# A change to a kernel

A Trainium2 kernel in raw Bass. Each change is traced through the code before it is run; then its result is given, and at the end why.

## The inputs

The reference program's inputs, by name, type and shape:

~~~text
x: float32 [16, 512, 128]
adj: float32 [16, 512, 512]
L0_gnn_w_se: float32 [3, 128]
L0_gnn_b_se: float32 [3]
L0_gnn_conv1_w: float32 [128, 128, 1]
L0_gnn_bn1_g: float32 [128]
L0_gnn_bn1_b: float32 [128]
L0_gnn_bn1_m: float32 [128]
L0_gnn_bn1_v: float32 [128]
L0_gnn_conv2_w: float32 [128, 128, 17]
L0_gnn_bn2_g: float32 [128]
L0_gnn_bn2_b: float32 [128]
L0_gnn_bn2_m: float32 [128]
L0_gnn_bn2_v: float32 [128]
L0_gnn_w_msg: float32 [128, 128]
L0_gnn_b_msg: float32 [128]
L0_gnn_w_ih: float32 [384, 256]
L0_gnn_b_ih: float32 [384]
L0_gnn_w_hh: float32 [384, 128]
L0_gnn_b_hh: float32 [384]
L1_gnn_W: float32 [128, 128]
L1_gnn_bW: float32 [128]
L1_gnn_wai: float32 [1, 128]
L1_gnn_bai: float32 [1]
L1_gnn_waj: float32 [1, 128]
L1_gnn_baj: float32 [1]
~~~

## The kernel

This version passes the check below. Parts that the changes do not touch are left out, as marked.

~~~python
import concourse.bass as bass
from concourse import mybir
from contextlib import ExitStack
F32 = mybir.dt.float32
F32R = mybir.dt.float32r
ALU = mybir.AluOpType
ACT = mybir.ActivationFunctionType
class Turn:
    def __init__(self, parity, before, prev, now, loaded, stored, layer0=True, layer1=True,
                 final=True, first0=False, first1=False):
        self.parity = parity
        self.now = now
        self.prev = prev
        self.before = before
        self.loaded = loaded
        self.stored = stored
        self.layer0, self.layer1, self.final = layer0, layer1, final
        self.first0 = first0
        self.first1 = first1
def resnorm_kernel(nc, x, adj, w_se, b_se, conv1_w, bn1_g, bn1_b, bn1_m, bn1_v, conv2_w, bn2_g,
                   bn2_b, bn2_m, bn2_v, w_msg, b_msg, w_ih, b_ih, w_hh, b_hh, W, bW, wai, bai,
                   waj, baj, out):
    G, N, D = x.shape
    P = 128
    C = N // P
    TAPS = conv2_w.shape[2]
    PAD = TAPS // 2
    SE = w_se.shape[0]
    AUG = D + 4
    KU = 4 * SE + 4
    VOFF = 32
    EPS = 1e-5
    ALPHA = 0.2
    SINK = -1e9
    MASKED = -9e15 / ALPHA
    ctx = ExitStack()
    with ctx:
        def sb(name, shape, dt=F32):
            return ctx.enter_context(nc.sbuf_tensor(name, shape, dt))
        def sem(name):
            return ctx.enter_context(nc.semaphore(name))
# ... lines 42 to 50 left out
        EVEN, ODD = TAPS // 2 + 1, TAPS // 2
# ... lines 52 to 57 left out
        NW = 1 + ODD + TAPS + 9
# ... lines 59 to 61 left out
        IH_CONV, IH_MSG, HH = CONV2 + TAPS, CONV2 + TAPS + 3, CONV2 + TAPS + 6
# ... lines 63 to 83 left out
        HALF = N // 2
        HW = HALF + PAD
# ... lines 86 to 95 left out
        U, V = sb("U", [KU, N], F32R), sb("V", [KU, N], F32R)
        E = sb("E", [P, 2, N])
        AT = sb("AT", [P, 2, N])
# ... lines 99 to 114 left out
        AJ, AI = D, D + 1
# ... lines 116 to 122 left out
        stats2, mv2 = sb("stats2", [P, C, 6]), sb("mv2", [P, C, 2])
        var_eps2, rstd2 = sb("var_eps2", [P, C]), sb("rstd2", [P, C])
        out_sb = sb("out_sb", [P, C, D])
        bank = [ctx.enter_context(nc.psum_tensor(f"bank{k}", [P, N], F32)) for k in range(8)]
        B_CONV = B_R = bank[0]
        B_Z, B_IN, B_HN = bank[1], bank[2], bank[3]
        B_A, B_B = bank[4], bank[5]
        B_C, B_D = bank[6], bank[7]
        def chunk(ap, c, width=P):
            return ap[:, c * width:(c + 1) * width]
        y2_row = y2[:].rearrange("p c d -> p (c d)")
        P_BANKS = (B_R, B_B, B_IN, B_D)
        def pair(b):
            return b[:, 0:2 * AUG].rearrange("p (c f) -> p c f", c=2)
# ... lines 137 to 142 left out
        x_loaded, adj_loaded, out_free = sem("x_loaded"), sem("adj_loaded"), sem("out_free")
# ... lines 144 to 162 left out
        def column(v):
            return v.rearrange("(p a) -> p a", a=1)
        def row_everywhere(v):
            return v.rearrange("(a n) -> a n", a=1).to_broadcast([P, v.shape[0]])
        def run_turns(eng, turn):
            turn(Turn(0, None, None, 1, 16, None, layer1=False, final=False, first0=True))
            turn(Turn(1, None, 1, 2, 32, None, final=False, first1=True))
            regs = {}
            for name in ("gm1", "g0", "g1", "g2", "s0", "s1", "s2", "s3"):
                regs[name] = eng.alloc_register(name)
            with eng.Fori(2, G, 2) as g:
                for k, name in enumerate(("gm1", "g0", "g1", "g2")):
                    eng.reg_add(regs[name], g, k - 1)
                for k in range(4):
                    eng.reg_mul(regs[f"s{k}"], regs[("gm1", "g0", "g1", "g2")[k]], 16)
                v = {name: eng.snap(r, min_val=1) for name, r in regs.items()}
                turn(Turn(0, v["gm1"], v["g0"], v["g1"], v["s2"], v["s0"]))
                turn(Turn(1, v["g0"], v["g1"], v["g2"], v["s3"], v["s1"]))
            turn(Turn(G % 2, G - 1, G, None, None, 16 * (G - 1), layer0=False))
            turn(Turn((G + 1) % 2, G, None, None, None, 16 * G, layer0=False, layer1=False))
        block = ctx.enter_context(nc.Block())
        @block.sync
        def _(sp):
# ... lines 186 to 192 left out
            sp.dma_start(raw_W, W).then_inc(weights_loaded, 16)
            sp.dma_start(adj_in[:], adj_dram[0]).then_inc(adj_loaded, 16)
            def load_x(g, here):
                sp.wait_ge(s["xT_mm"], here)
                sp.dma_start(x_in[:], x_dram[g]).then_inc(x_loaded, 16)
            def load_adj(g, here):
                sp.wait_ge(s["adjT_mm3"], here)
                sp.wait_ge(s["no_edge_done"], here)
                sp.dma_start(adj_in[:], adj_dram[g]).then_inc(adj_loaded, 16)
            def store(g, here):
                sp.wait_ge(s["out_done"], here)
                sp.dma_start(out_dram[g], out_sb[:]).then_inc(out_free, 16)
# ... lines 205 to 250 left out
                def x_times():
                    pool.wait_ge(s["tz3_done"], t.prev)
                    if not t.first1:
                        pool.wait_ge(s["y_done"], t.before)
                    pool.tensor_tensor(x_part[:], tz3[:], xT[:, 1 - par, :], ALU.mult).then_inc(s["x_part_done"], 1)
                def distance_columns():
                    def u_view(a):
                        return uv[:, :, 2 * SE * a:2 * SE * (a + 1)].rearrange("p c (b k) -> p c b k", b=2)
                    def v_view(a):
                        return uv[:, :, VOFF:VOFF + 4 * SE].rearrange("p c (b a k) -> p c b a k", b=2, a=2)[:, :, :, a, :]
                    sv = msg_raw[:, :, D:D + SE]
                    def twice(ap):
                        return ap.rearrange("p c (b k) -> p c b k", b=1).to_broadcast([P, C, 2, SE])
# ... lines 264 to 294 left out
                def AT_low(c):
                    pool.wait_ge(s[f"ATh_done{c}"], t.now)
                    if not t.first0:
                        pool.wait_ge(s["nmp_mm"], t.prev)
                    pool.tensor_tensor(ATl[:, c, :], AT[:, c % 2, :], ATh[:, c, :].bitcast(F32),
                                       ALU.subtract).then_inc(s[f"ATl_done{c}"], 1)
                def layer_norm_power():
                    pool.wait_ge(s["var_done"], t.prev)
                    pool.tensor_tensor(rstd[:], var_eps[:], half_power[:], ALU.pow).then_inc(s["rstd_done"], 1)
                def message_low():
                    pool.wait_ge(s["msgh_done"], t.now)
                    if not t.first0:
                        pool.wait_ge(s["nmp_mm"], t.prev)
                    pool.tensor_tensor(msgl[:], msg[:], msgh[:].bitcast(F32), ALU.subtract).then_inc(s["msgl_done"], 1)
                def output_power():
                    pool.wait_ge(s["var2_done"], t.before)
                    pool.tensor_tensor(rstd2[:], var_eps2[:], half_power[:], ALU.pow).then_inc(s["rstd2_done"], 1)
                def z_low():
                    pool.wait_ge(s["zh_done"], t.prev)
                    if not t.first1:
                        pool.wait_ge(s["att_mm"], t.before)
                    pool.tensor_tensor(zl[:], z[:, :, 0:D], zh[:].bitcast(F32), ALU.subtract).then_inc(s["zl_done"], 1)
                def output():
                    pool.wait_ge(constants_ready, 1)
                    pool.wait_ge(s["rstd2_done"], t.before)
                    pool.wait_ge(out_free, t.stored)
                    for c in range(C):
                        last = pool.tensor_scalar(out_sb[:, c, :], y2[:, c, :], mv2[:, c, 0:1], rstd2[:, c:c + 1],
                                                 ALU.subtract, ALU.mult)
                    last.then_inc(s["out_done"], 1)
# ... lines 325 to 346 left out
        def _(act):
# ... lines 348 to 359 left out
            def turn(t):
                par = t.parity
                def exp_dist(c):
                    act.wait_ge(s[f"dist_mm{c}"], t.now)
                    if c >= 2:
                        act.wait_ge(s[f"AT_done{c - 2}"], t.now)
                    elif not t.first0:
                        act.wait_ge(s[f"AT_done{c + 2}"], t.prev)
                    act.activation(E[:, c % 2, :], B_A[:], ACT.Exp).then_inc(s[f"E_done{c}"], 1)
                def p_out(c):
                    act.wait_ge(s[f"pT_mm{c}"], t.before)
                    act.activation(pTh[:, :, c * P:(c + 1) * P],
                                   P_BANKS[c][:].rearrange("p (m n) -> p m n", m=C),
                                   ACT.Copy).then_inc(s[f"pTh_done{c}"], 1)
                def AT_high(c):
                    act.wait_ge(s[f"AT_done{c}"], t.now)
                    if not t.first0:
                        act.wait_ge(s["nmp_mm"], t.prev)
                    act.activation(ATh[:, c, :], AT[:, c % 2, :], ACT.Copy).then_inc(s[f"ATh_done{c}"], 1)
                def x_out():
# ... lines 380 to 386 left out
                    act.activation(xh[:], B_A[:], ACT.Copy).then_inc(s["xh_done"], 1)
                def hidden_n():
                    act.wait_ge(s["hn_mm"], t.now)
                    act.wait_ge(params_ready, 1)
                    if not t.first0:
                        act.wait_ge(s["q1_done"], t.prev)
                    act.activation(ghb[:], B_HN[:], ACT.Identity, bias=gru_half[:, 2:3],
                                   scale=0.5).then_inc(s["ghb_done"], 1)
                def r_gate():
                    act.wait_ge(s["gates_mm"], t.prev)
                    if not t.first1:
                        act.wait_ge(s["q1_done"], t.before)
                    act.activation(tr[:], B_R[:], ACT.Tanh, bias=gru_half[:, 0:1], scale=0.5).then_inc(s["tr_done"], 1)
                def z_gate():
# ... lines 401 to 404 left out
                    act.wait_ge(s["tz_done"], t.prev)
                    if not t.first1:
                        act.wait_ge(s["x_part_done"], t.before)
                    act.activation(tz3[:], tz[:], ACT.Identity, bias=three_col[:]).then_inc(s["tz3_done"], 1)
# ... lines 409 to 418 left out
                def h_odd_high():
                    act.wait_ge(s["h1_done"], t.now)
                    if t.first0:
                        act.wait_ge(constants_ready, 4)
                    else:
                        act.wait_ge(s["conv2_mm"], t.prev)
                    act.activation(hh[:, 0, PAD // 2:PAD // 2 + HALF], h1[:, 3:3 + N:2],
                                   ACT.Copy).then_inc(s["hho_done"], 1)
                def n_gate():
                    act.wait_ge(s["q2_done"], t.prev)
                    if not t.first1:
                        act.wait_ge(s["n_part_done"], t.before)
                    act.activation(nn[:], q2[:], ACT.Tanh, bias=gru_bi[:, 2:3]).then_inc(s["nn_done"], 1)
                def h_difference_high():
                    act.wait_ge(s["h_diff_done"], t.now)
                    if not t.first0:
                        act.wait_ge(s["conv2_mm"], t.prev)
                        act.wait_ge(s["hld_done"], t.prev)
                    act.activation(hh[:, 1:3, :], h_diff[:], ACT.Copy).then_inc(s["hhd_done"], 1)
                def message():
                    act.wait_ge(s["msg_raw1"], t.now)
                    if not t.first0:
                        act.wait_ge(s["msgl_done"], t.prev)
                    act.activation(msg[:], msg_raw[:, :, 0:D], ACT.Relu).then_inc(s["msg_done"], 1)
                    act.wait_ge(s["msg_done"], t.now)
                    if not t.first0:
                        act.wait_ge(s["nmp_mm"], t.prev)
                    act.activation(msgh[:], msg[:], ACT.Copy).then_inc(s["msgh_done"], 1)
                def attention_out():
                    act.wait_ge(s["att_mm"], t.before)
                    act.activation(oT[:], B_HN[:], ACT.Copy).then_inc(s["oT_done"], 1)
                def V_out():
                    act.wait_ge(s["uv_mm"], t.now)
                    if not t.first0:
                        act.wait_ge(s["dist_mm3"], t.prev)
                    act.activation(V[:], B_A[VOFF:VOFF + KU, :], ACT.Copy).then_inc(s["V_done"], 1)
                def x1_high():
                    act.wait_ge(s["x1T_mm"], t.prev)
                    if not t.first1:
                        act.wait_ge(s["z_mm1"], t.before)
                    act.activation(x1h[:], B_C[:], ACT.Copy).then_inc(s["x1h_done"], 1)
                def z_high():
                    act.wait_ge(s["z_done1"], t.prev)
                    if not t.first1:
                        act.wait_ge(s["att_mm"], t.before)
                        act.wait_ge(s["zl_done"], t.before)
                    act.activation(zh[:], z[:, :, 0:D], ACT.Copy).then_inc(s["zh_done"], 1)
                def small_slope(c):
                    act.wait_ge(s[f"ajm_done{c}"], t.prev)
                    if c == 0:
                        act.wait_ge(s["ai_small_done"], t.prev)
                    if not t.first1:
                        act.wait_ge(s[f"pT_mm{c}"], t.before)
                    act.activation(scores[:, c, :], ajm[:, c, :], ACT.Identity, bias=ai_small[:, c:c + 1],
                                   scale=ALPHA).then_inc(s[f"e_small{c}"], 1)
                def conv_relu():
                    act.wait_ge(s["conv_sum_done"], t.now)
                    if not t.first0:
                        act.wait_ge(s["xcl_done"], t.prev)
                    act.activation(xc[:], conv_sum[:], ACT.Relu, bias=bn_shift[:, 1:2]).then_inc(s["xc_done"], 1)
                def sink_exp():
                    act.wait_ge(s["sink_in_done"], t.prev)
                    if not t.first1:
                        act.wait_ge(s["den_done"], t.before)
                    act.activation(sink[:], sink_in[:], ACT.Exp).then_inc(s["sink_done"], 1)
                def exp_scores(c, when):
                    act.wait_ge(s[f"e_done{c}"], when)
                    act.activation(scores[:, c, :], scores[:, c, :], ACT.Exp, bias=neg_max[:, c:c + 1],
                                   accum_out=row_sum[:, c:c + 1]).then_inc(s[f"p_done{c}"], 1)
                def aggregate_high():
                    act.wait_ge(s["nmp_mm"], t.now)
                    if not t.first0:
                        act.wait_ge(s["gates_mm"], t.prev)
                    act.activation(xnh[:], B_A[:], ACT.Copy).then_inc(s["xnh_done"], 1)
                if t.layer0:
                    x_out()
                if t.layer1:
                    r_gate()
                if t.layer0:
                    h_out()
                    h_odd_high()
                if t.layer1:
                    z_gate()
                    n_gate()
                if t.layer0:
                    h_difference_high()
                if t.final:
                    p_out(0)
                    exp_scores(2, t.before)
                    exp_scores(3, t.before)
                if t.layer0:
                    message()
                if t.final:
                    p_out(1)
                if t.layer0:
                    V_out()
                if t.final:
                    p_out(2)
                    p_out(3)
                if t.layer0:
                    exp_dist(0)
                if t.layer1:
                    x1_high()
                if t.layer0:
                    exp_dist(1)
                    AT_high(0)
                    exp_dist(2)
                    AT_high(1)
                if t.final:
                    attention_out()
                if t.layer1:
                    z_high()
                if t.layer0:
                    exp_dist(3)
                    AT_high(2)
                if t.layer1:
                    small_slope(0)
                if t.layer0:
                    AT_high(3)
                if t.layer1:
                    small_slope(1)
                if t.layer0:
                    conv_relu()
                if t.layer1:
                    small_slope(2)
                    small_slope(3)
                if t.layer0:
                    aggregate_high()
                    hidden_n()
                if t.layer1:
                    sink_exp()
                    exp_scores(0, t.prev)
                    exp_scores(1, t.prev)
            act.wait_ge(params_loaded, 18 * 16)
            run_turns(act, turn)
        @block.vector
        def _(dve):
            bn4 = bn[:].rearrange("p (n k) -> p n k", n=2)
            dve.wait_ge(params_loaded, 18 * 16)
            dve.tensor_scalar(bn_tmp[:], bn4[:, :, 3], EPS, None, ALU.add).then_inc(setup_dve, 1)
            dve.memset(msg_bias[:, D + SE:AUG], 0.0).then_inc(out_free, 16)
            dve.memset(z_bias[:, D + 2:AUG], 0.0)
            dve.memset(aug_full[:], 0.0).then_inc(setup_dve, 1)
            dve.tensor_tensor(gru_half[:, 0:2], gru_bi[:, 0:2], gru_bh[:, 0:2], ALU.add)
            dve.tensor_copy(gru_half[:, 2:3], gru_bh[:, 2:3]).then_inc(setup_dve, 1)
            dve.wait_ge(setup_dve, 3)
            dve.tensor_scalar(gru_half[:], gru_half[:], 0.5, None, ALU.mult).then_inc(setup_dve, 1)
            dve.wait_ge(setup_pow, 1)
# ... lines 567 to 595 left out
            def by_parity(ap):
                return ap.rearrange("p (i e) -> p e i", e=2)
            def bias_pair(b):
                return b[:].rearrange("p (c f) -> p c f", c=1).to_broadcast([P, 2, AUG])
            def turn(t):
                par = t.parity
                def mask_AT(c):
                    dve.wait_ge(s[f"E_done{c}"], t.now)
                    dve.wait_ge(s[f"adjT_mm{c}"], t.now)
                    if c >= 2:
                        dve.wait_ge(s[f"ATh_done{c - 2}"], t.now)
                        dve.wait_ge(s[f"ATl_done{c - 2}"], t.now)
                    elif not t.first0:
                        dve.wait_ge(s[f"ATh_done{c + 2}"], t.prev)
                        dve.wait_ge(s[f"ATl_done{c + 2}"], t.prev)
                    dve.tensor_tensor(AT[:, c % 2, :], E[:, c % 2, :], (B_B, B_IN)[c % 2][:],
                                      ALU.mult).then_inc(s[f"AT_done{c}"], 1)
                def p_out(c):
                    dve.wait_ge(s[f"pT_mm{c}"], t.before)
                    dve.wait_ge(s[f"pTh_done{c}"], t.before)
                    here = pTh[:, :, c * P:(c + 1) * P]
                    dve.tensor_tensor(pTl[:, :, c * P:(c + 1) * P],
                                      P_BANKS[c][:].rearrange("p (m n) -> p m n", m=C), here.bitcast(F32),
                                      ALU.subtract).then_inc(s[f"pTl_done{c}"], 1)
                def x_low():
                    dve.wait_ge(s["xh_done"], t.now)
                    dve.wait_ge(s["xT_done"], t.now)
                    if not t.first0:
                        dve.wait_ge(s["xgates_mm"], t.prev)
                    dve.tensor_tensor(xl[:], xT[:, par, :], xh[:].bitcast(F32),
                                      ALU.subtract).then_inc(s["xl_done"], 1)
                def denominator():
                    if not t.layer1:
                        dve.wait_ge(s["out_done"], G - 1)
                    else:
                        dve.wait_ge(s["no_edge_done"], t.prev)
                    dve.wait_ge(s["sink_done"], t.before)
                    dve.wait_ge(s["p_done3"], t.before)
                    dve.tensor_tensor(den[:], row_sum[:], sink[:], ALU.add).then_inc(s["den_done"], 1)
                    dve.wait_ge(s["den_done"], t.before)
                    dve.reciprocal(rden[:], den[:]).then_inc(s["rden_done"], 1)
                def n_hidden():
                    dve.wait_ge(s["tr_done"], t.prev)
                    dve.wait_ge(s["ghb_done"], t.prev)
                    if not t.first1:
                        dve.wait_ge(s["q2_done"], t.before)
                    dve.scalar_tensor_tensor(out=q1[:], in0=tr[:], scalar=1.0, in1=ghb[:], op0=ALU.add,
                                             op1=ALU.mult).then_inc(s["q1_done"], 1)
                def n_sum():
                    dve.wait_ge(s["q1_done"], t.prev)
                    if not t.first1:
                        dve.wait_ge(s["nn_done"], t.before)
                    dve.tensor_tensor(q2[:], q1[:], B_IN[:], ALU.add).then_inc(s["q2_done"], 1)
                def h_odd_low():
                    body = slice(PAD // 2, PAD // 2 + HALF)
                    dve.wait_ge(s["hho_done"], t.now)
                    if not t.first0:
                        dve.wait_ge(s["conv2_mm"], t.prev)
                    dve.tensor_tensor(hl[:, 0, body], h1[:, 3:3 + N:2], hh[:, 0, body].bitcast(F32),
                                      ALU.subtract).then_inc(s["hlo_done"], 1)
                def n_times():
                    dve.wait_ge(s["nn_done"], t.prev)
                    dve.wait_ge(s["tz_done"], t.prev)
                    if not t.first1:
                        dve.wait_ge(s["y_done"], t.before)
                    dve.scalar_tensor_tensor(out=n_part[:], in0=tz[:], scalar=-1.0, in1=nn[:], op0=ALU.add,
                                             op1=ALU.mult).then_inc(s["n_part_done"], 1)
                def y_sum():
                    dve.wait_ge(s["n_part_done"], t.prev)
                    dve.wait_ge(s["x_part_done"], t.prev)
                    if not t.first1:
                        dve.wait_ge(s["yT_mm"], t.before)
                    dve.tensor_tensor(y[:], x_part[:], n_part[:], ALU.subtract).then_inc(s["y_done"], 1)
                def messages(k):
                    dve.wait_ge(s[f"msg_mm{k}"], t.now)
                    if not t.first0:
                        dve.wait_ge(s["msg_done"], t.prev)
                        dve.wait_ge(s["uv_sl"], t.prev)
                    dve.tensor_tensor(msg_raw[:, 2 * k:2 * k + 2, :], pair((B_A, B_B)[k]), bias_pair(msg_bias),
                                      ALU.add).then_inc(s[f"msg_raw{k}"], 1)
                def h_difference_low():
                    dve.wait_ge(s["hhd_done"], t.now)
                    if not t.first0:
                        dve.wait_ge(s["conv2_mm"], t.prev)
                    dve.tensor_tensor(hl[:, 1:3, :], h_diff[:], hh[:, 1:3, :].bitcast(F32),
                                      ALU.subtract).then_inc(s["hld_done"], 1)
                def U_out():
                    dve.wait_ge(s["uv_mm"], t.now)
                    if not t.first0:
                        dve.wait_ge(s["dist_mm3"], t.prev)
                    dve.tensor_copy(U[:], B_A[0:KU, :]).then_inc(s["U_done"], 1)
                def normalise():
                    dve.wait_ge(s["rstd_done"], t.prev)
                    for c in range(C):
                        last = dve.tensor_scalar(x1[:, 1 - par, c, :], chunk(B_C, c), mv[:, c, 0:1], rstd[:, c:c + 1],
                                                 ALU.subtract, ALU.mult)
                    last.then_inc(s["x1_done"], 1)
                def shared_sum():
                    dve.wait_ge(s["shared_mm"], t.now)
                    if not t.first0:
                        dve.wait_ge(s["conv_sum_done"], t.prev)
                    dve.scalar_tensor_tensor(
                        out=by_parity(x_shared[:]),
                        in0=B_Z[:, 0:HALF].rearrange("p (e i) -> p e i", e=1).to_broadcast([P, 2, HALF]),
                        scalar=bn_scale[:, 1:2], in1=by_parity(xT[:, par, :]), op0=ALU.mult,
                        op1=ALU.add).then_inc(s["x_shared_done"], 1)
                def second_sum():
                    dve.wait_ge(s["rden_done"], t.before)
                    dve.wait_ge(s["o_mm"], t.before)
                    for c in range(C):
                        last = dve.scalar_tensor_tensor(out=y2[:, c, :], in0=chunk(B_HN, c), scalar=rden[:, c:c + 1],
                                                        in1=x1[:, par, c, :], op0=ALU.mult, op1=ALU.add)
                    last.then_inc(s["y2_done"], 1)
                def x1_low():
                    dve.wait_ge(s["x1h_done"], t.prev)
                    if not t.first1:
                        dve.wait_ge(s["z_mm1"], t.before)
                    dve.tensor_tensor(x1l[:], B_C[:], x1h[:].bitcast(F32), ALU.subtract).then_inc(s["x1l_done"], 1)
                def z_sum():
                    for k, b in enumerate((B_C, B_D)):
                        dve.wait_ge(s[f"z_mm{k}"], t.prev)
                        if not t.first1:
                            dve.wait_ge(s["zl_done"], t.before)
                            dve.wait_ge(s["zh_done"], t.before)
# ... lines 720 to 723 left out
                    dve.wait_ge(s["z_done1"], t.prev)
                    if not t.first1:
                        dve.wait_ge(s["e_small3"], t.before)
                    dve.tensor_scalar(ai_small[:], z[:, :, AI], ALPHA, None, ALU.mult).then_inc(s["ai_small_done"], 1)
                def edges(c):
                    dve.wait_ge(constants_ready, 1)
                    dve.wait_ge(s["ajb_mm"], t.prev)
                    dve.wait_ge(s["no_edge_done"], t.prev)
                    if not t.first1:
                        dve.wait_ge(s[f"e_done{c}"], t.before)
                        dve.wait_ge(s[f"e_small{c}"], t.before)
                        dve.wait_ge(s["u_max_done"], t.before)
                    dve.tensor_tensor_reduce(out=ajm[:, c, :], in0=no_edge[:, c, :], in1=B_C[:], scale=1.0,
                                             scalar=-3.0e38, op0=ALU.add, op1=ALU.max,
                                             accum_out=amax[:, c:c + 1]).then_inc(s[f"ajm_done{c}"], 1)
                def conv_sum_up():
                    dve.wait_ge(s["conv2_mm"], t.now)
                    dve.wait_ge(s["x_shared_done"], t.now)
                    if not t.first0:
                        dve.wait_ge(s["xc_done"], t.prev)
                    dve.scalar_tensor_tensor(out=by_parity(conv_sum[:]),
                                             in0=B_CONV[:].rearrange("p (e i) -> p e i", e=2),
                                             scalar=bn_scale[:, 1:2], in1=by_parity(x_shared[:]), op0=ALU.mult,
                                             op1=ALU.add).then_inc(s["conv_sum_done"], 1)
                def row_max():
                    dve.wait_ge(s["ajm_done3"], t.prev)
                    dve.tensor_tensor(u_max[:], amax[:], z[:, :, AI], ALU.add).then_inc(s["u_max_done"], 1)
                def conv_high():
                    dve.wait_ge(s["xc_done"], t.now)
                    if not t.first0:
                        dve.wait_ge(s["conv_gates_mm"], t.prev)
                        dve.wait_ge(s["xcl_done"], t.prev)
                    dve.tensor_copy(xch[:], xc[:]).then_inc(s["xch_done"], 1)
                def row_leaky():
                    dve.wait_ge(s["u_max_done"], t.prev)
                    dve.scalar_tensor_tensor(out=leaky_max[:], in0=u_max[:], scalar=ALPHA, in1=u_max[:],
                                             op0=ALU.mult, op1=ALU.max).then_inc(s["leaky_max_done"], 1)
                def conv_low():
                    dve.wait_ge(s["xch_done"], t.now)
                    dve.tensor_tensor(xcl[:], xc[:], xch[:].bitcast(F32), ALU.subtract).then_inc(s["xcl_done"], 1)
                def row_negative():
                    dve.wait_ge(s["leaky_max_done"], t.prev)
                    if not t.first1:
                        dve.wait_ge(s["p_done3"], t.before)
                    dve.tensor_scalar(neg_max[:], leaky_max[:], SINK, -1.0, ALU.max,
                                      ALU.mult).then_inc(s["neg_max_done"], 1)
                    dve.wait_ge(s["neg_max_done"], t.prev)
                    if not t.first1:
                        dve.wait_ge(s["sink_done"], t.before)
                    dve.tensor_scalar(sink_in[:], neg_max[:], SINK, None, ALU.add).then_inc(s["sink_in_done"], 1)
                def leaky(c):
                    dve.wait_ge(s[f"e_small{c}"], t.prev)
                    dve.scalar_tensor_tensor(out=scores[:, c, :], in0=ajm[:, c, :], scalar=z[:, c, AI:AI + 1],
                                             in1=scores[:, c, :], op0=ALU.add,
                                             op1=ALU.max).then_inc(s[f"e_done{c}"], 1)
                def aggregate_low():
                    dve.wait_ge(s["xnh_done"], t.now)
                    if not t.first0:
                        dve.wait_ge(s["gates_mm"], t.prev)
                    dve.tensor_tensor(xnl[:], B_A[:], xnh[:].bitcast(F32), ALU.subtract).then_inc(s["xnl_done"], 1)
                def edge_mask():
                    dve.wait_ge(adj_loaded, t.loaded)
                    if t.layer1:
                        dve.wait_ge(s["ajm_done3"], t.prev)
                    dve.tensor_scalar(no_edge, adj_in[:], 0.0, MASKED, ALU.is_le,
                                      ALU.mult).then_inc(s["no_edge_done"], 1)
                if t.layer0:
                    x_low()
                if t.layer1:
                    n_hidden()
                    n_sum()
                if t.layer0:
                    h_odd_low()
                    messages(0)
                if t.layer1:
                    n_times()
                    y_sum()
                if t.layer0:
                    messages(1)
                    h_difference_low()
                if t.final:
                    denominator()
                    p_out(0)
                if t.layer1:
                    layer_norm_stats(t.prev, B_C[:], "yT_mm", stats, "")
                if t.final:
                    p_out(1)
                if t.layer1:
                    layer_norm_var(t.prev, stats, mv, var_eps, "", 4 * EPS)
                if t.layer0:
                    U_out()
                if t.final:
                    p_out(2)
                if t.layer1:
                    normalise()
                if t.final:
                    p_out(3)
                if t.layer0:
                    mask_AT(0)
                if t.layer1:
                    x1_low()
                if t.layer0:
                    shared_sum()
                    mask_AT(1)
                if t.layer1:
                    z_sum()
                if t.layer0:
                    mask_AT(2)
                if t.layer1:
                    edges(0)
                if t.layer0:
                    mask_AT(3)
                if t.final:
                    second_sum()
                if t.layer1:
                    edges(1)
                if t.layer0:
                    conv_sum_up()
                if t.layer1:
                    edges(2)
                    edges(3)
                if t.final:
                    layer_norm_stats(t.before, y2_row, "y2_done", stats2, "2")
                if t.layer1:
                    row_max()
                if t.layer0:
                    conv_high()
                if t.layer1:
                    row_leaky()
                if t.layer0:
                    conv_low()
                if t.final:
                    layer_norm_var(t.before, stats2, mv2, var_eps2, "2", EPS)
                if t.layer1:
                    row_negative()
                    leaky(0)
                if t.layer0:
                    aggregate_low()
                if t.layer1:
                    leaky(1)
                    leaky(2)
                    leaky(3)
                if t.layer0:
                    edge_mask()
            def layer_norm_stats(when, src, ready, stats, tag):
                dve.wait_ge(s[ready], when)
                for c in range(C):
                    last = dve.bn_stats(stats[:, c, :], src[:, c * P:(c + 1) * P])
                last.then_inc(s[f"stats{tag}_done"], 1)
            def layer_norm_var(when, stats, mv, var_eps, tag, eps):
                dve.wait_ge(constants_ready, 1)
                dve.wait_ge(s[f"stats{tag}_done"], when)
                for c in range(C):
                    last = dve.bn_aggr(mv[:, c, :], stats[:, c, :])
                last.then_inc(s[f"mv{tag}_done"], 1)
                dve.wait_ge(s[f"mv{tag}_done"], when)
                dve.tensor_scalar(var_eps[:], mv[:, :, 1], eps, None, ALU.add).then_inc(s[f"var{tag}_done"], 1)
            run_turns(dve, turn)
        @block.tensor
        def _(pe):
            def three(out, w, r, start, stop):
                pe.matmul(out, w[0], r[0], start=start, stop=False)
                pe.matmul(out, w[0], r[1], start=False, stop=False)
                return pe.matmul(out, w[1], r[0], start=False, stop=stop)
            def weight(k):
                return wh[:, k, :], wl[:, k, :]
# ... lines 890 to 903 left out
            for k, raw in enumerate(raws):
                if k % C == 0 and k >= 4 * C:
                    pe.wait_ge(w_split, k // C - 3)
                last = pe.transpose(chunk(bank[(k // C) % 4], k % C), raw, ident[:])
# ... lines 908 to 911 left out
            CONVS = 3 * EVEN - 1
            X, XC, XN = (xh, xl), (xch, xcl), (xnh, xnl)
            def full(pr):
                return pr[0][:], pr[1][:]
            def turn(t):
                par = t.parity
                def conv2(first, end):
                    for k in range(first, end):
                        a, part = k % EVEN, k // EVEN
                        if k == 0:
                            pe.wait_ge(s["hlo_done"], t.now)
                            if t.layer1:
                                pe.wait_ge(s["tz_done"], t.prev)
                        if k == EVEN:
                            pe.wait_ge(s["hld_done"], t.now)
                            if t.final:
                                pe.wait_ge(s["pTl_done0"], t.before)
                        w = ((CONV_SUM + a if a < ODD else CONV2 + TAPS - 1), CONV2 + 2 * a, CONV2 + 2 * a + 1)[part]
                        last = three((B_Z[:, 0:HALF], B_CONV[:, 0:HALF], B_CONV[:, HALF:N])[part], weight(w),
                                     (hh[:, part, a:a + HALF], hl[:, part, a:a + HALF]),
                                     a == 0, a == (EVEN, EVEN, ODD)[part] - 1)
                        if k == EVEN - 1:
                            last.then_inc(s["shared_mm"], 1)
                    if end == CONVS:
                        last.then_inc(s["conv2_mm"], 1)
                def dist_adj(c):
                    if c == 0:
                        pe.wait_ge(s["U_done"], t.now)
                        pe.wait_ge(s["V_done"], t.now)
                        pe.wait_ge(adj_loaded, t.loaded)
                    else:
                        pe.wait_ge(s[f"E_done{c - 1}"], t.now)
                    pe.matmul(B_A[:], U[:, c * P:(c + 1) * P], V[:], start=True, stop=True).then_inc(s[f"dist_mm{c}"], 1)
                    if c == 0:
                        pe.wait_ge(s["msg_raw1"], t.now)
                        if t.final:
                            pe.wait_ge(s["pTl_done1"], t.before)
                    elif c == 1:
                        if t.layer1:
                            pe.wait_ge(s["q2_done"], t.prev)
                        if t.final:
                            pe.wait_ge(s["pTl_done2"], t.before)
                    else:
                        pe.wait_ge(s[f"AT_done{c - 2}"], t.now)
                    for n in range(C):
                        last = pe.transpose(chunk((B_B, B_IN)[c % 2], n), adj_in[:, n, c * P:(c + 1) * P], ident[:])
                    last.then_inc(s[f"adjT_mm{c}"], 1)
                def message(k):
                    pe.wait_ge(s[("xh_done", "h1_done")[k]], t.now)
                    for c in (2 * k, 2 * k + 1):
                        last = three(pair((B_A, B_B)[k])[:, c % 2, :], (chunk(xh, c), chunk(xl, c)),
                                     (msg_wh[:], msg_wl[:]), True, True)
                    last.then_inc(s[f"msg_mm{k}"], 1)
# ... lines 965 to 972 left out
                def x_turn():
                    pe.wait_ge(x_loaded, t.loaded)
                    if not t.first0:
                        pe.wait_ge(s["xnl_done"], t.prev)
                    for c in range(C):
                        last = pe.transpose(chunk(B_A, c), x_in[:, c, :], ident[:])
                    last.then_inc(s["xT_mm"], 1)
                def gates():
                    pe.wait_ge(s["xnl_done"], t.prev)
                    for a, b in enumerate((B_R, B_Z, B_IN)):
                        last = three(b[:], weight(IH_MSG + a), full(XN), False, True)
                    last.then_inc(s["gates_mm"], 1)
                def conv1():
                    pe.wait_ge(s["xl_done"], t.now)
                    if not t.first0:
                        pe.wait_ge(s["AT_done3"], t.prev)
                    three(B_B[:], weight(CONV1), full(X), True, True).then_inc(s["conv1_mm"], 1)
                def y_turn():
                    pe.wait_ge(s["y_done"], t.prev)
                    for c in range(C):
                        last = pe.transpose(chunk(B_C, c), y[:, c * P:(c + 1) * P], ident[:])
                    last.then_inc(s["yT_mm"], 1)
                def p_turn(c):
                    pe.wait_ge(s[f"p_done{c}"], t.before)
                    if t.layer0 and c == 1:
                        pe.wait_ge(s["msg_raw1"], t.now)
                    if t.layer1 and c == 0:
                        pe.wait_ge(s["tr_done"], t.prev)
                    for m in range(C):
                        last = pe.transpose(chunk(P_BANKS[c], m), scores[:, c, m * P:(m + 1) * P], ident[:])
                    last.then_inc(s[f"pT_mm{c}"], 1)
                def uv_turn():
                    pe.wait_ge(constants_ready, 7)
                    pe.wait_ge(s["uv_done"], t.now)
                    pe.wait_ge(s["msg_raw0"], t.now)
                    for c in range(C):
                        last = pe.transpose(B_A[0:VOFF + KU, c * P:(c + 1) * P], uv[:, c, :], ident[:])
                    last.then_inc(s["uv_mm"], 1)
                def x1_turn():
                    pe.wait_ge(s["x1_done"], t.prev)
                    for c in range(C):
                        last = pe.transpose(chunk(B_C, c), x1[:, 1 - par, c, :], ident[:])
                    last.then_inc(s["x1T_mm"], 1)
                def attention():
                    for c in range(C):
                        pe.wait_ge(s[f"pTl_done{c}"], t.before)
                    pe.wait_ge(s["zl_done"], t.before)
                    if t.layer1:
                        pe.wait_ge(s["ghb_done"], t.prev)
                    for c in range(C):
                        last = three(B_HN[:], (zh[:, c, :], zl[:, c, :]), (pTh[:, c, :], pTl[:, c, :]),
                                     c == 0, c == C - 1)
                    last.then_inc(s["att_mm"], 1)
                def attention_turn():
                    pe.wait_ge(s["oT_done"], t.before)
                    for c in range(C):
                        last = pe.transpose(chunk(B_HN, c), oT[:, c * P:(c + 1) * P], ident[:])
                    last.then_inc(s["o_mm"], 1)
                def z_product():
                    pe.wait_ge(s["x1l_done"], t.prev)
                    for k, b in enumerate((B_C, B_D)):
                        for c in (2 * k, 2 * k + 1):
                            last = three(pair(b)[:, c % 2, :], (chunk(x1h, c), chunk(x1l, c)),
                                         (z_wh[:], z_wl[:]), True, True)
                        last.then_inc(s[f"z_mm{k}"], 1)
                def aj_everywhere():
                    pe.wait_ge(s["z_done1"], t.prev)
                    for c in range(C):
                        last = pe.transpose(chunk(B_C, c), z[:, c, AJ:AJ + 1].to_broadcast([P, P]), ident[:])
                    last.then_inc(s["ajb_mm"], 1)
                def x_gates():
                    if t.final:
                        pe.wait_ge(s["y2_done"], t.before)
                    if t.layer1:
                        pe.wait_ge(s["ghb_done"], t.prev)
                    three(B_HN[:], weight(HH + 2), full(X), True, True).then_inc(s["hn_mm"], 1)
                    pe.wait_ge(s["x_shared_done"], t.now)
                    three(B_Z[:], weight(HH + 1), full(X), True, False)
                def x_gate_r():
                    pe.wait_ge(s["conv_sum_done"], t.now)
                    three(B_R[:], weight(HH), full(X), True, False).then_inc(s["xgates_mm"], 1)
                def aggregate():
                    pe.wait_ge(s["E_done3"], t.now)
                    pe.wait_ge(s["msgl_done"], t.now)
                    for c in range(C):
                        pe.wait_ge(s[f"ATh_done{c}"], t.now)
                        pe.wait_ge(s[f"ATl_done{c}"], t.now)
                        last = three(B_A[:], (msgh[:, c, :], msgl[:, c, :]), (ATh[:, c, :], ATl[:, c, :]),
                                     c == 0, c == C - 1)
                    last.then_inc(s["nmp_mm"], 1)
                def conv_gates():
                    pe.wait_ge(s["xcl_done"], t.now)
                    three(B_Z[:], weight(IH_CONV + 1), full(XC), False, False)
                    three(B_IN[:], weight(IH_CONV + 2), full(XC), True, False)
                    three(B_R[:], weight(IH_CONV), full(XC), False, False).then_inc(s["conv_gates_mm"], 1)
# ... lines 1068 to 1071 left out
                if t.layer0:
                    conv1()
                    message(0)
                if t.final:
                    p_turn(0)
                if t.layer0:
                    message(1)
                    conv2(0, 9)
                if t.layer1:
                    y_turn()
                if t.final:
                    p_turn(1)
                    p_turn(2)
                    p_turn(3)
                if t.layer0:
                    uv_turn()
                    conv2(9, 13)
                    dist_adj(0)
                    conv2(13, 16)
                if t.layer1:
                    x1_turn()
                if t.layer0:
                    dist_adj(1)
                    conv2(16, 17)
                if t.layer1:
                    z_product()
                if t.layer0:
                    dist_adj(2)
                if t.final:
                    attention()
                if t.layer1:
                    aj_everywhere()
                if t.layer0:
                    dist_adj(3)
                    conv2(17, 20)
                if t.final:
                    attention_turn()
                if t.layer0:
                    conv2(20, CONVS)
                    x_gates()
                    aggregate()
                    x_gate_r()
                    conv_gates()
            run_turns(pe, turn)
_IN = ['x', 'adj', 'L0_gnn_w_se', 'L0_gnn_b_se', 'L0_gnn_conv1_w', 'L0_gnn_bn1_g', 'L0_gnn_bn1_b',
       'L0_gnn_bn1_m', 'L0_gnn_bn1_v', 'L0_gnn_conv2_w', 'L0_gnn_bn2_g', 'L0_gnn_bn2_b',
       'L0_gnn_bn2_m', 'L0_gnn_bn2_v', 'L0_gnn_w_msg', 'L0_gnn_b_msg', 'L0_gnn_w_ih', 'L0_gnn_b_ih',
       'L0_gnn_w_hh', 'L0_gnn_b_hh', 'L1_gnn_W', 'L1_gnn_bW', 'L1_gnn_wai', 'L1_gnn_bai',
       'L1_gnn_waj', 'L1_gnn_baj']
def kernel(**inputs):
    import numpy as _np
    import concourse.bacc as _bacc
    from concourse import mybir as _mybir
    from concourse.bass_utils import run_bass_kernel_spmd as _run
    nc = _bacc.Bacc("TRN2", target_bir_lowering=False, num_devices=1)
    arrays, args = {}, []
    for name in _IN:
        a = _np.ascontiguousarray(inputs[name])
        arrays[f"in_{name}_dram"] = a
        args.append(nc.dram_tensor(f"in_{name}_dram", a.shape, _mybir.dt.from_np(a.dtype),
                                   kind="ExternalInput").ap())
    out = nc.dram_tensor("out_dram", inputs["x"].shape, _mybir.dt.float32, kind="ExternalOutput").ap()
# ... lines 1134 to 1137 left out
~~~

## The check

Each version is built for the chip and then run in the instruction-level simulator with its race detector on. The run must end, and the outputs must be finite and agree with the reference within bounds. A version can fail by a data race, a semaphore race, a deadlock, NaN or inf, wrong values, a read of memory that it has not written, or a refusal by the build. The simulator fills memory that was never written with NaN and refuses most reads of bytes that still belong to an earlier tile.

## Change 1, to the kernel above

~~~diff
--- before.py
+++ after.py
@@ -506,11 +506,9 @@
                     p_out(0)
                     exp_scores(2, t.before)
                     exp_scores(3, t.before)
+                    p_out(1)
                 if t.layer0:
                     message()
-                if t.final:
-                    p_out(1)
-                if t.layer0:
                     V_out()
                 if t.final:
                     p_out(2)
@@ -524,30 +522,30 @@
                     AT_high(0)
                     exp_dist(2)
                     AT_high(1)
+                if t.layer1:
+                    small_slope(0)
+                if t.layer0:
+                    exp_dist(3)
+                if t.layer1:
+                    small_slope(1)
+                if t.layer0:
+                    AT_high(2)
                 if t.final:
                     attention_out()
                 if t.layer1:
                     z_high()
-                if t.layer0:
-                    exp_dist(3)
-                    AT_high(2)
-                if t.layer1:
-                    small_slope(0)
+                    small_slope(2)
                 if t.layer0:
                     AT_high(3)
-                if t.layer1:
-                    small_slope(1)
-                if t.layer0:
                     conv_relu()
                 if t.layer1:
-                    small_slope(2)
                     small_slope(3)
-                if t.layer0:
-                    aggregate_high()
-                    hidden_n()
-                if t.layer1:
                     sink_exp()
                     exp_scores(0, t.prev)
+                if t.layer0:
+                    hidden_n()
+                    aggregate_high()
+                if t.layer1:
                     exp_scores(1, t.prev)
             act.wait_ge(params_loaded, 18 * 16)
             run_turns(act, turn)
@@ -771,8 +769,8 @@
                     if not t.first1:
                         dve.wait_ge(s["sink_done"], t.before)
                     dve.tensor_scalar(sink_in[:], neg_max[:], SINK, None, ALU.add).then_inc(s["sink_in_done"], 1)
-                def leaky(c):
-                    dve.wait_ge(s[f"e_small{c}"], t.prev)
+                def leaky(c, when):
+                    dve.wait_ge(s[f"e_small{c}"], when)
                     dve.scalar_tensor_tensor(out=scores[:, c, :], in0=ajm[:, c, :], scalar=z[:, c, AI:AI + 1],
                                              in1=scores[:, c, :], op0=ALU.add,
                                              op1=ALU.max).then_inc(s[f"e_done{c}"], 1)
@@ -782,24 +780,27 @@
                         dve.wait_ge(s["gates_mm"], t.prev)
                     dve.tensor_tensor(xnl[:], B_A[:], xnh[:].bitcast(F32), ALU.subtract).then_inc(s["xnl_done"], 1)
                 def edge_mask():
-                    dve.wait_ge(adj_loaded, t.loaded)
-                    if t.layer1:
-                        dve.wait_ge(s["ajm_done3"], t.prev)
+                    dve.wait_ge(s["adjT_mm3"], t.prev)
+                    if not t.first1:
+                        dve.wait_ge(s["ajm_done3"], t.before)
                     dve.tensor_scalar(no_edge, adj_in[:], 0.0, MASKED, ALU.is_le,
                                       ALU.mult).then_inc(s["no_edge_done"], 1)
                 if t.layer0:
                     x_low()
-                if t.layer1:
+                if t.final:
+                    leaky(3, t.before)
+                if t.layer1:
+                    edge_mask()
                     n_hidden()
                     n_sum()
                 if t.layer0:
                     h_odd_low()
                     messages(0)
+                    messages(1)
                 if t.layer1:
                     n_times()
                     y_sum()
                 if t.layer0:
-                    messages(1)
                     h_difference_low()
                 if t.final:
                     denominator()
@@ -812,17 +813,16 @@
                     layer_norm_var(t.prev, stats, mv, var_eps, "", 4 * EPS)
                 if t.layer0:
                     U_out()
+                if t.layer1:
+                    normalise()
                 if t.final:
                     p_out(2)
                 if t.layer1:
-                    normalise()
+                    x1_low()
                 if t.final:
                     p_out(3)
                 if t.layer0:
                     mask_AT(0)
-                if t.layer1:
-                    x1_low()
-                if t.layer0:
                     shared_sum()
                     mask_AT(1)
                 if t.layer1:
@@ -831,40 +831,34 @@
                     mask_AT(2)
                 if t.layer1:
                     edges(0)
+                    edges(1)
+                    edges(2)
                 if t.layer0:
                     mask_AT(3)
+                if t.layer1:
+                    edges(3)
                 if t.final:
                     second_sum()
                 if t.layer1:
-                    edges(1)
+                    row_max()
+                    row_leaky()
+                if t.final:
+                    layer_norm_stats(t.before, y2_row, "y2_done", stats2, "2")
+                if t.layer1:
+                    row_negative()
                 if t.layer0:
                     conv_sum_up()
-                if t.layer1:
-                    edges(2)
-                    edges(3)
-                if t.final:
-                    layer_norm_stats(t.before, y2_row, "y2_done", stats2, "2")
-                if t.layer1:
-                    row_max()
+                if t.final:
+                    layer_norm_var(t.before, stats2, mv2, var_eps2, "2", EPS)
+                if t.layer1:
+                    leaky(0, t.prev)
+                    leaky(1, t.prev)
                 if t.layer0:
                     conv_high()
-                if t.layer1:
-                    row_leaky()
-                if t.layer0:
                     conv_low()
-                if t.final:
-                    layer_norm_var(t.before, stats2, mv2, var_eps2, "2", EPS)
-                if t.layer1:
-                    row_negative()
-                    leaky(0)
-                if t.layer0:
                     aggregate_low()
                 if t.layer1:
-                    leaky(1)
-                    leaky(2)
-                    leaky(3)
-                if t.layer0:
-                    edge_mask()
+                    leaky(2, t.prev)
             def layer_norm_stats(when, src, ready, stats, tag):
                 dve.wait_ge(s[ready], when)
                 for c in range(C):
@@ -1092,22 +1086,23 @@
                     x1_turn()
                 if t.layer0:
                     dist_adj(1)
-                    conv2(16, 17)
+                    conv2(16, 18)
                 if t.layer1:
                     z_product()
                 if t.layer0:
                     dist_adj(2)
+                    conv2(18, 19)
+                if t.layer1:
+                    aj_everywhere()
                 if t.final:
                     attention()
-                if t.layer1:
-                    aj_everywhere()
                 if t.layer0:
                     dist_adj(3)
-                    conv2(17, 20)
+                    conv2(19, 21)
                 if t.final:
                     attention_turn()
                 if t.layer0:
-                    conv2(20, CONVS)
+                    conv2(21, CONVS)
                     x_gates()
                     aggregate()
                     x_gate_r()
~~~

### Trace

1. Hunks in order.
 - ACT first hunk: `p_out(1)` moves ahead of `message()`; PSUM bank B_B, semaphores pT_mm1 and pTh_done1.
 - ACT second hunk: small_slope, exp_dist(3), AT_high(2), attention_out, z_high, conv_relu, sink_exp, exp_scores(0), hidden_n and aggregate_high are reordered; scores, ajm, E, ATh, B_A, B_HN.
 - DVE `leaky(c, when)`: the wait value is now an argument; e_small and e_done.
 - DVE `edge_mask`: waits become adjT_mm3 >= prev and ajm_done3 >= before; adj_in, no_edge, no_edge_done.
 - DVE order, first part: leaky(3, before) and edge_mask go to the start of the turn; messages(1) precedes n_times.
 - DVE order, middle: normalise precedes p_out(2), and x1_low precedes p_out(3); B_C, B_IN, B_D.
 - DVE order, end: edges, row_max, row_leaky, row_negative, the second layer norm, leaky and conv_high are reordered.
 - PE: conv2 splits become 16-18, 18-19, 19-21 and 21-CONVS; aj_everywhere goes ahead of attention.

2. ACT p_out(1) before message: can this close a cycle? It waits pT_mm1. PE reaches p_turn(1) after message(1), conv2(0,9) and y_turn. p_turn(1) waits msg_raw1, which DVE gives in messages(1), from msg_mm1. y_turn waits y_done, from n_part_done and x_part_done. None of the printed waits needs msg_done or msgh_done of this turn. The Pool call order is left out. On the printed lines no cycle appears.

3. ACT middle order. small_slope(0) needs ajm_done0. DVE runs mask_AT(2), then edges(0). mask_AT(2) needs E_done2, and exp_dist(2) is ahead of small_slope(0). edges(0) needs ajb_mm, and aj_everywhere follows dist_adj(2), which needs E_done1 and AT_done0. exp_dist(3) needs dist_mm3, which PE issues after attention; that needs `zl_done` of before, `ghb_done` of prev and the pTl values, none of them later on ACT. small_slope(1) and (2) need edges(1) and (2), which stand ahead of mask_AT(3). conv_relu needs conv_sum_done; conv_sum_up stands after second_sum, whose o_mm needs oT_done from attention_out, already ahead on ACT. sink_exp needs row_negative, also ahead of conv_sum_up. The order is live.

4. leaky(3) in the next turn. First trip: Turn(1) has final true only if passed; its call gives final=False, so nothing runs. At g=2 before=1, and leaky(3, 1) waits e_small3 >= 1, made in Turn(1). The last turn has before=G, so e_done3 reaches G. Does z_sum overwrite `z[:, c, AI:AI + 1]` first? denominator waits p_done3 of before, which ACT issues after e_done3, and stands ahead of z_sum. ajm[:, 3] is rewritten only after `dve.wait_ge(s[f"e_done{c}"], t.before)`. neg_max is rewritten after p_done3. This use is ordered.

5. edge_mask. In Turn(1) it waits adjT_mm3 >= 1, the last transposes of graph 1, whose PE stream waited adj_loaded. load_adj waits `no_edge_done` at `here`, so adj_in still holds graph 1. In a middle turn with now=5, it waits adjT_mm3 >= 4 and ajm_done3 >= 3; then edges of graph 4 wait no_edge_done >= 4. The last layer1 turn makes value G. The order of the SP calls is left out; x_low ahead of edge_mask needs x of the new graph, so the order of load_x and load_adj matters, and that line is not shown.

6. messages(1) before n_times: msg_mm1 needs h1_done and p_turn(0), which needs p_done0 and tr_done. None follows n_times. Closed.

7. normalise before p_out(2). normalise reads B_C after rstd_done and writes x1; p_out(2) reads B_IN, bank 3. The next PE writer of B_IN is dist_adj(1), which waits `pe.wait_ge(s["pTl_done2"], t.before)`. So that bank is held by a direct wait.

8. x1_low before p_out(3). p_out(3) reads `P_BANKS[c][:]`, with `P_BANKS = (B_R, B_B, B_IN, B_D)`, so c=3 is B_D, bank 7. The next PE writer of B_D is z_product, `for k, b in enumerate((B_C, B_D))`, whose printed wait is only `pe.wait_ge(s["x1l_done"], t.prev)`. Formerly x1_low stood after p_out(3) and mask_AT(0) on the DVE queue, so x1l_done came after that read. Now x1l_done is raised by the instruction in front of p_out(3).

9. Does another PE wait cover pTl_done3 before z_product? At g=2, parity 0, now=3, prev=2, before=1, PE runs as follows.
 - p_turn(3), which writes bank 7.
 - uv_turn: uv_done, msg_raw0.
 - conv2 up to 16: hld_done and pTl_done0.
 - dist_adj(0): U_done, V_done, adj_loaded, msg_raw1 and pTl_done1. U_out is ahead of p_out(3).
 - x1_turn: x1_done, from normalise, ahead of p_out(3).
 - dist_adj(1): E_done0, q2_done, pTl_done2.
 - conv2(16, 18), then z_product with x1l_done >= 2.

 E_done0 >= 3 comes from ACT exp_dist(0), after ACT's own p_out(3), so ACT's read is covered. It waits dist_mm0 and AT_done2 of the previous turn, so it says nothing of DVE p_out(3). AT_done0 would cover it, but the first PE wait on it is in dist_adj(2), after z_product. attention waits pTl_done3, also after z_product.

10. Hence DVE's read of bank 7 by p_out(3) for graph 1 and PE's z_product matmuls into `pair(B_D)` for graph 2 have no chain between them. The matmuls for k=0 into B_C come first and usually give DVE time, but that is timing, not order. The Trainium skill's PSUM page says TensorE and VectorE on one bank and quadrant at once raise a collision; it asks for a semaphore guard by bank. The pTl values could also be taken from overwritten data.

11. Remaining places. The second layer norm's earlier writes to mv2 and var_eps2 follow y_sum's wait on x_part_done, Pool work later than the previous output as far as the turns imply. B_C: edges(3) precedes the next y_done on DVE. The conv2 splits still cover 0 to CONVS without gap, and conv2_mm is raised once at the end. aj_everywhere before attention: B_C is free after z_done1. aggregate writes B_A after E_done3, unchanged; aggregate_high and hidden_n use different banks, and aggregate_low waits xnh_done.

12. Weighing. No printed line closes a deadlock; the unseen Pool and SP orders stay open but are no evidence. The missing order on bank 7 arises in every turn with both final and layer1, first at g=2, and is visible to a detector that follows ordering whatever the timing. The forecast is a data race between z_product and DVE p_out(3) on B_D.

Verdict before the run: it fails with a data race (chance of passing: 4 in 100).

### Result

The version failed with a data race.

~~~text
PsumBankConflict: PSUM bank conflict (core 0): PE WRITE(bank7) and the earlier DVE READ(bank7) both use PSUM bank 7, partitions 0-31, and nothing orders them: the earlier instruction is DVE instruction #134 and engine PE is only synchronized with DVE instructions through #133.
Prior Instruction I-1212 : DVE TensorTensor wait:S[pTh_done3]>=R[DVE_DVE_gm1_snap_1117] out=[dt.float32r@pTl_set+384:[[2048, 128], [512, 4], [1, 128]]] in=[dt.float32@bank7_set:[[512, 128], [1, 512]], dt.float32@pTh_set+384:[[2048, 128], [512, 4], [1, 128]]] op=AluOpType.subtract  update:S[pTl_done3]++1
Current Instruction I-2345 :  PE Matmult out=[dt.float32@bank7_set:[[512, 128], [1, 132]]] in=[dt.float32r@z_wh_set:[[132, 128], [1, 132]], dt.float32r@x1h_set+256:[[512, 128], [1, 128]]] start_tensor_calc=True stop_tensor_calc=False tile_size=(128, 128) tile_position=(0, 0) 
~~~

## Why change 1 failed

Another version passed the same check. Against the failing version:

~~~diff
--- before.py
+++ after.py
@@ -1025,6 +1025,8 @@
                 def z_product():
                     pe.wait_ge(s["x1l_done"], t.prev)
                     for k, b in enumerate((B_C, B_D)):
+                        if k == 1 and t.final:
+                            pe.wait_ge(s["pTl_done3"], t.before)
                         for c in (2 * k, 2 * k + 1):
                             last = three(pair(b)[:, c % 2, :], (chunk(x1h, c), chunk(x1l, c)),
                                          (z_wh[:], z_wl[:]), True, True)
~~~

On DVE the change put `x1_low()` directly ahead of `p_out(3)`. `P_BANKS[3]` is `B_D`, bank 7, and `p_out(3)` subtracts `pTh` from it. PE's `z_product` waits only for `s["x1l_done"]`, then writes `B_C` and after that `pair(B_D)`. That increment now comes from the instruction in front of the bank 7 read, so PE knows DVE through #133 and the read is #134. Nothing earlier on PE helps: `dist_adj(1)` waits `pTl_done2`, and `E_done0` follows ACT's own `p_out(3)`, not DVE's.

In the passing kernel `x1_low()` stood after `p_out(3)` and `mask_AT(0)`, so on DVE's in-order queue `x1l_done` covered the read.

The repair adds `pe.wait_ge(s["pTl_done3"], t.before)` at `k == 1`, before the first `B_D` matmul. It is a real cure: the read's own increment is awaited, and `p_out(3)` itself waited `pTh_done3`.

The deciding rule is the message's: accesses of two engines to one PSUM bank and partitions must be ordered. The PSUM page agrees. On a chip, overlap raises `PSUM_COLLISION` and gives wrong reads, and a late read would find z products in place of the transposed scores; how often is not run.

The trace in hindsight. The forecast was right. Steps 8 and 9 decided it: the sole printed wait in `z_product`, then the search of PE's earlier waits. Step 9 is false in its order: it puts "conv2 up to 16" ahead of `dist_adj(0)`, while the code runs `conv2(9, 13)`, `dist_adj(0)`, `conv2(13, 16)`. The conclusion stands, since all of it precedes `z_product`. Step 7 calls `B_IN` bank 3; it is `bank[2]`, and bank 3 is `B_HN`; the wait on `pTl_done2` that it names is real. Step 4's "has final true only if passed" is false, since `final=True` is the default in `Turn`; what keeps `leaky(3)` out of Turn(1) is the `final=False` that the call passes. Step 11's statement about mv2 and var_eps2 ("as far as the turns imply") is a guess resting on the left-out Pool call order. Steps 2, 5 and 6 also lean on left-out lines. The passing version keeps the rest of the change, so its pass settles those open doubts for the check. Step 10's remark that the k=0 matmuls (six of them) usually give DVE time is not run.

To carry over. When an instruction that raises a semaphore moves ahead of another access on its in-order engine, check every waiter of that semaphore for buffers or PSUM banks that only the old queue position protected.
